# Graph transformer layer with edge aggregation, attention and top-two expert routing

A Trainium2 kernel in raw Bass, and a series of changes to it. Each change is traced through the code, then its result is given.

The kernel works on 49 row tiles of 128 nodes, taken in seven chunks of seven, with one instruction stream per engine. GpSimd gathers normalised rows through a 14-slot `ring`, TensorE turns each group of four into a window sum with a selection matrix, and VectorE adds the windows to `aggT`. The same streams carry key/value attention, the gate, and an expert phase of `NS` tiles in which `w1_sb`, `w2_sb`, `xg` and `yo` alternate between two buffers. Rows are scattered by slot to `xs`, expert results are picked back from `ys`, and a last normalisation writes `out`. Semaphores order everything across engines; those in `LEADERS` start at `LEAD` = 14, which `wait` adds to the awaited count, and drains or semaphore waits separate dependent VectorE steps.

## The inputs

The reference program's inputs, by name, type and shape:

~~~text
x: float32 [6250, 256]
src: int32 [106250]
dst: int32 [106250]
edge_weight: float32 [106250]
L0_gnn_weight: float32 [256, 256]
L0_mix_Wqkv: float32 [1536, 256]
L0_mix_Wout: float32 [256, 512]
L0_mix_bout: float32 [256]
L0_ffn_gate_w: float32 [256, 16]
L0_ffn_gate_b: float32 [16]
L0_ffn_w1: float32 [16, 256, 512]
L0_ffn_b1: float32 [16, 512]
L0_ffn_w2: float32 [16, 512, 256]
L0_ffn_b2: float32 [16, 256]
L0_ffn_gamma: float32 [256]
L0_ffn_beta: float32 [256]
~~~

## The kernel

This version passes the check below. Parts that the changes do not touch are left out, as marked.

~~~python
from contextlib import ExitStack
import concourse.bass as bass
from concourse import mybir
F32 = mybir.dt.float32
I32 = mybir.dt.int32
U32 = mybir.dt.uint32
ALU = mybir.AluOpType
ACT = mybir.ActivationFunctionType
AX = mybir.AxisListType
P = 128
N = 6250
D = 256
KD = D // P
CH = 7
NC = 7
NT = NC * CH
NP = NT * P
PADDED = NP - N
HEADS, DH = 8, 64
INNER = HEADS * DH
NJ = INNER // P
EPS = 1e-5
EDGES = 106250
GT = 4
BG = 2 * CH
BT = BG * GT
NB = -(-EDGES // (BT * P))
NG = NB * BG
ET = NB * BT
RING = 14
SEL = 8
W = 128
GW = 448
NW = NP // GW
E, F = 16, 512
FC = F // P
TS = 256
NS = (2 * N + E * (TS - 1)) // TS
NS += NS % 2
SLOTS = NS * TS
ZR = -(-(SLOTS + TS) // (NC * P))
XROWS = NC * ZR * P
assert NB == 2 * NC + 1 and BT % RING == 0 and BT % SEL == 0
W1ROW = KD * F + FC
W2ROW = FC * D
LEAD = BG
def gps_layer(nc, x, src, dst, first_dst, edge_w, gnn_w, wkv, wq, wout, bout, gate_w, gate_b,
              w1b, w2, b2, gamma, beta, out):
    table = nc.dram_tensor("normed_rows", (NP, D), F32, kind="Internal").ap()
    xs = nc.dram_tensor("rows_by_slot", (XROWS, D), F32, kind="Internal").ap()
    ys = nc.dram_tensor("results_by_slot", (SLOTS + TS, D), F32, kind="Internal").ap()
    with ExitStack() as ctx:
        def sb(name, shape, dt=F32):
            return ctx.enter_context(nc.sbuf_tensor(name, shape, dt))
        def sem(name):
            return ctx.enter_context(nc.semaphore(name))
        def sems(name, n):
            return [sem(f"{name}{i}") for i in range(n)]
        X2 = sb("X2", [P, NT, D])
        aggT = sb("aggT", [P, KD, NP])
        ring = sb("ring", [P, RING, D])
        S = sb("S", [P, SEL, W])
        wkv_sb = sb("wkv_sb", [P, KD, 2 * INNER])
# ... lines 64 to 66 left out
        M = sb("M", [P, KD, D])
# ... lines 68 to 75 left out
        tT = sb("tT", [P, 2, D])
        sq = sb("sq", [P, 2 * INNER])
        ks = sb("ks", [P, 2, INNER])
        vs = sb("vs", [P, 2, INNER])
# ... lines 80 to 87 left out
        gamma_b = sb("gamma_b", [P, D])
        beta_b = sb("beta_b", [P, D])
        gb_b = sb("gb_b", [P, E])
        logits = sb("logits", [P, CH, E])
        top8 = sb("top8", [P, CH, 8])
        top8_i = sb("top8_i", [P, CH, 8], U32)
        top = sb("top", [P, 2, NT])
        bn = sb("bn", [P, CH, 6])
        mv = sb("mv", [P, NT, 2])
        mvc = sb("mvc", [P, CH, 2])
        rstd = sb("rstd", [P, NT])
        nmr = sb("nmr", [P, NT])
        kv_var = sb("kv_var", [P, 2, 2 * HEADS])
        kv_r = sb("kv_r", [P, 2 * HEADS])
        kv_s = sb("kv_s", [P, 2, HEADS])
        eps_t = sb("eps_t", [P, 1])
        slot_f = sb("slot_f", [P, 2, NT + CH])
        zeros = sb("zeros", [P, D])
        prob = sb("prob", [P, 2, NT])
        sidx = sb("sidx", [P, 2, CH], I32)
        etab = sb("etab", [1, NS], I32)
        small = sb("small", [P, 160])
        flag = sb("flag", [1, 1], I32)
        idx_gen = sb("idx_gen", [P, GT], I32)
        late = aggT[:, :, :].rearrange("p k n -> p (k n)")
        at = [0]
        def take(n):
            at[0] += n
            return late[:, at[0] - n:at[0]]
        w1_sb = [take(W1ROW) for _ in range(2)]
        w2_sb = [take(W2ROW) for _ in range(2)]
# ... lines 119 to 123 left out
        R = E * NT
# ... lines 125 to 132 left out
        ps = ctx.enter_context(nc.psum_tensor("ps", [P, 8, 512], F32))
# ... lines 134 to 204 left out
        w1_in = sems("w1_in", 2)
        w2_in = sems("w2_in", 2)
        xg_in = sems("xg_in", 2)
        xg_turned = sem("xg_turned")
        xg_copied = sem("xg_copied")
        l1_done = sem("l1_done")
        relu_done = sem("relu_done")
        l2_done = sem("l2_done")
        y_done = sem("y_done")
        ys_out = sems("ys_out", 2)
        cidx_done = sem("cidx_done")
        picked = sems("picked", CH)
        y_again = sem("y_again")
        summed = sem("summed")
        f_stats = sem("f_stats")
        f_std = sem("f_std")
        f_rstd = sem("f_rstd")
        f_normed = sem("f_normed")
        f_done = sem("f_done")
        f_out = sems("f_out", CH)
        pool_past = sem("pool_past")
        dve_past = sem("dve_past")
        LEADERS = {"tensor": [group_done, gen_done, tile_turned, kv_done, dots_done, gnn_done, gate_done, y_turned,
                              mix_done, xg_turned, l1_done, l2_done],
                   "vector": [group_added, k_scaled, kv_var_done, mix_added, y_copied, logit_done, y_done, x2_done,
                              gen_added],
                   "scalar": [v_copied, kv_squared, turned_copied, xg_copied, relu_done]}
        ahead = {s for group in LEADERS.values() for s in group}
        def wait(eng, s, n):
            eng.wait_ge(s, n + LEAD if s in ahead else n)
        def start_counters(eng, names):
            for s in names:
                eng.sem_inc(s, LEAD)
        def prior(j):
            return 1 if j == 0 else 2
        def chunks(eng, first, last, body):
            with eng.Fori(first, last) as c:
                body(c)
        CONSTS = [(wkv_sb[:, :, :], wkv), (wq_sb[:, :, :], wq), (wout_sb[:, :, :], wout),
                  (gnn_sb[:, :, :], gnn_w), (ew[:, :], edge_w),
                  (gate_sb[:, :, :], gate_w), (dstrel[:, :].bitcast(I32), dst),
                  (base_i[:, :], first_dst.to_broadcast([P, NG])),
                  (bout_b[:, :], bout.to_broadcast([P, D])), (gamma_b[:, :], gamma.to_broadcast([P, D])),
                  (beta_b[:, :], beta.to_broadcast([P, D])), (gb_b[:, :], gate_b.to_broadcast([P, E]))]
        N_CONSTS = 16 * len(CONSTS)
        block = ctx.enter_context(nc.Block())
        @block.sync
        def _(sp):
            def load_x(c):
                for j in range(CH):
                    if not isinstance(c, int):
                        sp.wait_ge(x_in[j], 16 * c)
                    q = c * CH + j
                    sp.dma_start(X2[:, bass.ds(q, 1), :].rearrange("p a d -> p (a d)"),
                                 x[bass.ds(q * P, P), :]).then_inc(x_in[j], 16)
# ... lines 260 to 263 left out
            def store_table(c):
                sp.wait_ge(normed, CH * c + CH)
                sp.dma_start(table[bass.ds(c * (CH * P), CH * P), :].rearrange("(j p) d -> p j d", p=P),
                             X2[:, bass.ds(c * CH, CH), :]).then_inc(table_out, 16)
            chunks(sp, 0, NC, store_table)
            sp.wait_ge(table_out, 16 * NC)
            def load_tile(c, j, mix):
                q = c * CH + j
                wait(sp, tile_turned, q - CH + 1 + (NT if mix else 0))
                sp.dma_start(tile_in[:, j, :], table[bass.ds(q * P, P), :]).then_inc(tile_loaded[j], 16)
                if mix:
                    wait(sp, mix_added, q - CH + 1)
                    sp.dma_start(X2[:, bass.ds(q, 1), :].rearrange("p a d -> p (a d)"),
                                 x[bass.ds(q * P, P), :]).then_inc(x_again[j], 16)
            chunks(sp, 0, NC, lambda c: [load_tile(c, j, False) for j in range(CH)])
            chunks(sp, 0, NC, lambda c: [load_tile(c, j, True) for j in range(CH)])
            sp.wait_ge(flag_ready, 1)
            bad = sp.value_load(flag[0:1, 0:1], min_val=0, max_val=P)
            with sp.If(bad > 0):
                with sp.Fori(0, NG) as g:
                    wait(sp, gen_done, g * NW)
                    sp.dma_start(idx_gen[:, :], src[:, bass.ds(g * GT, GT)]).then_inc(gen_idx_in, 16)
            sp.wait_ge(slots_done, 1)
            def load_tiles(i):
                for s in range(2):
                    j = 2 * i + s
                    e = sp.value_load(etab[0:1, bass.ds(j, 1)], min_val=0, max_val=E - 1)
                    wait(sp, relu_done, j - 1)
                    sp.dma_start(w1_sb[s], w1b[bass.ds(e, 1)].rearrange("a p w -> (a p) w")).then_inc(w1_in[s], 16)
                    if isinstance(i, int):
                        if s == 0:
                            for q in range(CH):
                                sp.wait_ge(scattered[q], 32 * NC)
                    wait(sp, xg_turned, j - 1)
                    sp.dma_start(xg[s], xs[bass.ds(j * TS, TS), :].rearrange("(h p) d -> p h d", p=P)).then_inc(xg_in[s], 16)
                    wait(sp, l2_done, j - 1)
                    wait(sp, y_done, j - 1)
                    sp.dma_start(w2_sb[s], w2[bass.ds(e, 1)].rearrange("a p w -> (a p) w")).then_inc(w2_in[s], 16)
                    sp.dma_start(b2_sb[s], b2[bass.ds(e, 1), :].to_broadcast([P, D])).then_inc(w2_in[s], 16)
            load_tiles(0)
            chunks(sp, 1, NS // 2, load_tiles)
            def store_out(c):
                for j in range(CH):
                    q = c * CH + j
                    sp.wait_ge(f_done, q + 1)
                    sp.dma_start(out[bass.ds(q * P, P), :], tile_in[:, j, :]).then_inc(f_out[j], 16)
            chunks(sp, 0, NC, store_out)
            for j in range(CH):
                sp.wait_ge(f_out[j], 16 * NC)
        @block.gpsimd
        def _(pool):
# ... lines 315 to 323 left out
            pool.affine_select(out=upper[:], in_=ones[:], compare_op=ALU.is_gt, fill=0.0, base=0,
                               pattern=[[1, P]], channel_multiplier=-1).then_inc(pool_consts, 1)
            pool.iota(small[:, 128:129], [[0, 1]], base=0, channel_multiplier=1,
                      allow_small_or_imprecise_dtypes=True).then_inc(pool_consts, 1)
            pool.wait_ge(table_out, 16 * NC)
            def gather_block(b):
                for m in range(BT):
                    if m % (BT // 2) == 0:
                        pool.wait_ge(idx_in[m // (BT // 2)], 16 * (b + 1))
                    if (m - RING) // GT != (m - 1 - RING) // GT:
                        wait(pool, group_done, b * BG + (m - RING) // GT + 1)
                    if m % (BT // 2) == 0 or (m - RING) // GT != (m - 1 - RING) // GT:
                        pool.sem_inc(pool_past)
                    pool.indirect_dma_start(
                        out=ring[:, m % RING, :], out_offset=None, in_=table,
                        in_offset=bass.IndirectOffsetOnAxis(ap=idx[:, m // (BT // 2), m % (BT // 2):m % (BT // 2) + 1], axis=0),
                    ).then_inc(gathered[m % RING], 16)
            chunks(pool, 0, NB, gather_block)
            pool.wait_ge(flag_ready, 1)
            bad = pool.value_load(flag[0:1, 0:1], min_val=0, max_val=P)
            with pool.If(bad > 0):
                with pool.Fori(0, NG) as g:
                    pool.wait_ge(gen_idx_in, 16 * (g + 1))
                    wait(pool, group_done, NG)
                    pool.sem_inc(pool_past)
                    for t in range(GT):
                        pool.indirect_dma_start(
                            out=ring[:, t, :], out_offset=None, in_=table,
                            in_offset=bass.IndirectOffsetOnAxis(ap=idx_gen[:, t:t + 1], axis=0),
                        ).then_inc(gen_gathered[t], 16)
            pool.wait_ge(zero_out, 16 * (NC + 1))
            def scatter(c):
                pool.wait_ge(sidx_done, c + 1)
                for j in range(CH):
                    pool.wait_ge(row_ready, c * CH + j + 1)
                    pool.sem_inc(pool_past)
                    for k in range(2):
                        pool.indirect_dma_start(
                            out=xs, out_offset=bass.IndirectOffsetOnAxis(ap=sidx[:, k, j:j + 1], axis=0),
                            in_=tile_in[:, j, :], in_offset=None).then_inc(scattered[j], 16)
            chunks(pool, 0, NC, scatter)
            for s in range(2):
                pool.wait_ge(ys_out[s], 16 * (NS // 2))
            def pick(c):
                pool.wait_ge(cidx_done, c + 1)
                for j in range(CH):
                    wait(pool, x2_done, NT + c * CH + j - CH + 1)
                    pool.sem_inc(pool_past)
                    for k in range(2):
                        pool.indirect_dma_start(
                            out=ring[:, 2 * j + k, :], out_offset=None, in_=ys,
                            in_offset=bass.IndirectOffsetOnAxis(ap=sidx[:, k, j:j + 1], axis=0),
                        ).then_inc(picked[j], 16)
            chunks(pool, 0, NC, pick)
        @block.scalar
        def _(act):
            start_counters(act, LEADERS["scalar"])
            def load_idx(b, half):
                wait(act, group_done, (b - 1) * BG + (half + 1) * BG // 2)
                act.dma_start(idx[:, half, :], src[:, bass.ds(b * BT + half * (BT // 2), BT // 2)]).then_inc(idx_in[half], 16)
            load_idx(0, 0)
            load_idx(0, 1)
            act.wait_ge(pool_consts, 9)
            def norm_chunk(c):
                act.wait_ge(stats_done, c + 1)
                act.activation(rstd[:, bass.ds(c * CH, CH)], mv[:, bass.ds(c * CH, CH), 1], ACT.Sqrt,
                               bias=eps_t[:]).then_inc(std_done, 1)
                act.wait_ge(rstd_done, c + 1)
                for j in range(CH):
                    q = c * CH + j
                    act.activation(X2[:, bass.ds(q, 1), :], X2[:, bass.ds(q, 1), :], ACT.Identity,
                                   bias=nmr[:, bass.ds(q, 1)], scale=rstd[:, bass.ds(q, 1)]).then_inc(normed, 1)
            chunks(act, 0, NC, norm_chunk)
            def copy_turned(n, j):
                wait(act, tile_turned, n + 1)
                act.copy(tT[:, j % 2, :], tps).then_inc(turned_copied, 1)
            def kv_root(q, j):
                wait(act, kv_var_done, q + 1)
                act.activation(kv_var[:, j % 2, :], kv_var[:, j % 2, :], ACT.Sqrt, bias=eps_t[:],
                               scale=1.0 / DH).then_inc(kv_std_done, 1)
            def zero_slots(b):
                act.dma_start(xs[bass.ds(b * (ZR * P), ZR * P), :].rearrange("(p a) d -> p a d", p=P),
                              zeros[:].unsqueeze(1).to_broadcast([P, ZR, D])).then_inc(zero_out, 16)
            act.dma_start(ys[SLOTS:SLOTS + TS, :].rearrange("(p a) d -> p a d", p=P),
                          zeros[:].unsqueeze(1).to_broadcast([P, TS // P, D])).then_inc(zero_out, 16)
            def kv_tile(b, j, first):
                q = b * CH + j
# ... lines 411 to 421 left out
                wait(act, kv_var_done, q)
                act.activation(sq[:, :], wide[j % 2], ACT.Square).then_inc(kv_squared, 1)
                wait(act, dots_done, q - prior(j) + 1)
                act.copy(vs[:, j % 2, :], wide[j % 2][:, INNER:]).then_inc(v_copied, 1)
# ... lines 426 to 433 left out
            def mix_tile(b, j):
                q = b * CH + j
                if j == 4:
                    load_idx(b + NC + 1, 0)
                if j == 0:
                    load_idx(b + NC, 1)
                wait(act, mix_done, q - prior(j) + 1)
                copy_turned(NT + q, j)
# ... lines 442 to 444 left out
            def gate_chunk(c):
                for j in range(CH):
                    q = c * CH + j
                    wait(act, gnn_done, q - prior(j) + 1)
                    act.copy(aT[:, j % 2, :].rearrange("p (k n) -> p k n", k=KD),
                             aggT[:, :, bass.ds(q * P, P)]).then_inc(agg_staged, 1)
                act.wait_ge(y_stats, c + 1)
                act.activation(rstd[:, bass.ds(c * CH, CH)], mv[:, bass.ds(c * CH, CH), 1], ACT.Sqrt,
                               bias=eps_t[:]).then_inc(y_std, 1)
# ... lines 454 to 462 left out
            def rows_chunk(c):
                for j in range(CH):
                    q = c * CH + j
                    if isinstance(c, int):
                        wait(act, tile_turned, 2 * NT)
                    else:
                        act.wait_ge(scattered[j], 32 * c)
                    act.activation(tile_in[:, j, :], X2[:, bass.ds(q, 1), :], ACT.Identity,
                                   bias=nmr[:, bass.ds(q, 1)], scale=rstd[:, bass.ds(q, 1)]).then_inc(row_ready, 1)
            rows_chunk(0)
            chunks(act, 1, NC, rows_chunk)
            def xg_copy(j, s):
                wait(act, xg_turned, j + 1)
                act.copy(xgT[s], ps[:, 2 + s, :].rearrange("p (k t) -> p k t", k=KD)).then_inc(xg_copied, 1)
            def moe_act(i, last=False):
                for s in range(2):
                    j = 2 * i + s
                    wait(act, l1_done, j + 1)
                    wait(act, l2_done, j - 1)
                    for f in range(FC):
                        r = act.activation(hT[s][:, f, :], wide[s][:, f * TS:(f + 1) * TS], ACT.Relu,
                                           bias=w1_sb[s][:, KD * F + f:KD * F + f + 1])
                    r.then_inc(relu_done, 1)
                    if not (last and s == 1):
                        xg_copy(j + 1, 1 - s)
                    store_y(j - 1, 1 - s, isinstance(i, int) and i == 0 and s == 0)
            def store_y(j, s, skip=False):
                if skip:
                    return
                wait(act, y_done, j + 1)
                act.dma_start(ys[bass.ds(j * TS, TS), :].rearrange("(h p) d -> p h d", p=P), yo[s]).then_inc(ys_out[s], 16)
            xg_copy(0, 0)
            moe_act(0)
            chunks(act, 1, NS // 2 - 1, moe_act)
            moe_act(NS // 2 - 1, last=True)
            store_y(NS - 1, 1)
            def out_chunk(c):
                for j in range(CH):
                    q = c * CH + j
                    if isinstance(c, int):
                        act.wait_ge(scattered[j], 32 * NC)
                    else:
                        act.wait_ge(f_out[j], 16 * c)
                    act.activation(tile_in[:, j, :], X2[:, bass.ds(q, 1), :], ACT.Identity,
                                   bias=nmr[:, bass.ds(q, 1)], scale=rstd[:, bass.ds(q, 1)]).then_inc(y_again, 1)
                act.wait_ge(f_stats, c + 1)
                act.activation(small[:, 8:8 + CH], small[:, 16:16 + CH], ACT.Sqrt, bias=eps_t[:]).then_inc(f_std, 1)
                act.wait_ge(f_rstd, c + 1)
                for j in range(CH):
                    act.activation(tile_in[:, j, :], tile_in[:, j, :], ACT.Identity,
                                   bias=small[:, 32 + j:33 + j], scale=small[:, 24 + j:25 + j]).then_inc(f_normed, 1)
            out_chunk(0)
            chunks(act, 1, NC, out_chunk)
        @block.vector
        def _(dve):
            start_counters(dve, LEADERS["vector"])
            def stats_chunk(c):
                for j in range(CH):
                    dve.wait_ge(x_in[j], 16 * (c + 1))
                    dve.sem_inc(dve_past)
                    dve.bn_stats(bn[:, j, :], X2[:, bass.ds(c * CH + j, 1), :].rearrange("p a d -> p (a d)"))
                dve.drain()
                for j in range(CH):
                    dve.bn_aggr(mvc[:, j, :], bn[:, j, :])
                dve.drain()
                dve.tensor_copy(mv[:, bass.ds(c * CH, CH), :], mvc[:, :, :]).then_inc(stats_done, 1)
                dve.wait_ge(std_done, c + 1)
                cols = bass.ds(c * CH, CH)
                dve.reciprocal(rstd[:, cols], rstd[:, cols])
                dve.drain()
                dve.scalar_tensor_tensor(out=nmr[:, cols], in0=mv[:, cols, 0], scalar=-1.0, in1=rstd[:, cols],
                                         op0=ALU.mult, op1=ALU.mult).then_inc(rstd_done, 1)
            chunks(dve, 0, NC, stats_chunk)
            dve.wait_ge(consts_in, N_CONSTS)
            dve.wait_ge(pool_consts, 9)
# ... lines 538 to 542 left out
            dve.tensor_copy(base_i[:], base_f[:])
            d3 = dstrel[:, :].rearrange("p (g t) -> p g t", t=GT)
            dve.tensor_tensor(d3, d3, base_f[:, :].unsqueeze(2).to_broadcast([P, NG, GT]), ALU.subtract)
            dve.drain()
            dve.tensor_reduce(small[:, 0:1], dstrel[:, :], AX.X, ALU.max)
            dve.tensor_reduce(small[:, 1:2], dstrel[:, :], AX.X, ALU.min)
            dve.drain()
            dve.tensor_scalar(small[:, 2:3], small[:, 0:1], float(W), None, ALU.is_ge)
            dve.tensor_scalar(small[:, 3:4], small[:, 1:2], 0.0, None, ALU.is_lt)
            dve.drain()
            dve.tensor_tensor(small[:, 4:5], small[:, 2:3], small[:, 3:4], ALU.max).then_inc(bad_found, 1)
            dve.wait_ge(bad_counted, 1)
            dve.tensor_copy(flag[:, :], ps[0:1, 3, 0:1]).then_inc(flag_ready, 1)
# ... lines 556 to 563 left out
            def select(b, g):
                wait(dve, group_done, b * BG + g - 1)
                for t in range(GT):
                    m = g * GT + t
                    ins = dve.tensor_scalar(S[:, m % SEL, :], iota[:, 0:W], dstrel[:, bass.ds(b * BT + m, 1)],
                                            ew[:, bass.ds(b * BT + m, 1)], ALU.is_equal, ALU.mult)
                ins.then_inc(selected, 1)
            def add_group(b, g):
                G = b * BG + g
                start = dve.value_load(base_i[0:1, bass.ds(G, 1)], min_val=0, max_val=NP - W)
                wait(dve, group_done, G + 1)
                wait(dve, group_added, G)
                win = aggT[:, :, bass.ds(start, W)]
                dve.tensor_tensor(win, win, aggps[g % 2].rearrange("p (k n) -> p k n", k=KD),
                                  ALU.add).then_inc(group_added, 1)
            def kv_stats(q, j):
                wait(dve, kv_squared, q + 1)
                dve.tensor_reduce(kv_var[:, j % 2, :], sq[:, :].rearrange("p (h d) -> p h d", d=DH), AX.X,
                                  ALU.add).then_inc(kv_var_done, 1)
            def kv_recip(q, j):
                dve.wait_ge(kv_std_done, q + 1)
                dve.reciprocal(kv_r[:, :], kv_var[:, j % 2, :]).then_inc(kv_r_done, 1)
                dve.wait_ge(kv_r_done, 2 * q + 1)
                dve.tensor_tensor(kv_s[:, j % 2, :], kv_r[:, 0:HEADS], kv_r[:, HEADS:], ALU.mult).then_inc(kv_r_done, 1)
                dve.wait_ge(kv_r_done, 2 * q + 2)
                wait(dve, dots_done, q - prior(j) + 1)
                dve.tensor_tensor(ks[:, j % 2, :].rearrange("p (h d) -> p h d", d=DH),
                                  wide[j % 2][:, 0:INNER].rearrange("p (h d) -> p h d", d=DH),
                                  kv_s[:, j % 2, :].unsqueeze(2).to_broadcast([P, HEADS, DH]),
                                  ALU.mult).then_inc(k_scaled, 1)
            def kv_step(b, j, first):
                q = b * CH + j
                head = first and j == 0
                select(b, 2 * j)
                if not head:
                    add_group(b if j else b - 1, (2 * j - 1) % BG)
                    kv_stats(q - 1, (j - 1) % CH)
                select(b, 2 * j + 1)
                add_group(b, 2 * j)
                if not head:
                    kv_recip(q - 1, (j - 1) % CH)
# ... lines 605 to 634 left out
            with dve.If(bad > 0):
                dve.memset(aggT[:, :, :], 0.0)
                dve.drain()
                with dve.Fori(0, NG) as g:
# ... lines 639 to 641 left out
                    with dve.Fori(0, NW) as v:
                        wait(dve, gen_done, g * NW + v)
                        for t in range(GT):
                            dve.tensor_scalar(Sgen[:, t, :], iota[:, :], dst_gen[:, t:t + 1],
                                              ew[:, bass.ds(g * GT + t, 1)], ALU.is_equal, ALU.mult)
                        dve.drain().then_inc(gen_selected, 1)
                        dve.tensor_scalar(dst_gen, dst_gen, float(-GW), None, ALU.add)
# ... lines 649 to 652 left out
            dve.drain().then_inc(agg_final, 1)
            def gate_chunk(c):
                for j in range(CH):
                    q = c * CH + j
                    row = X2[:, bass.ds(q, 1), :].rearrange("p a d -> p (a d)")
                    wait(dve, gnn_done, q + 1)
                    dve.tensor_tensor(row, row, wide[j % 2][:, 0:D], ALU.add).then_inc(x2_done, 1)
                    if j:
                        wait(dve, x2_done, q)
                        dve.sem_inc(dve_past)
                        dve.bn_stats(bn[:, j - 1, :], X2[:, bass.ds(q - 1, 1), :].rearrange("p a d -> p (a d)"))
                wait(dve, x2_done, c * CH + CH)
                dve.sem_inc(dve_past)
                dve.bn_stats(bn[:, CH - 1, :], X2[:, bass.ds(c * CH + CH - 1, 1), :].rearrange("p a d -> p (a d)"))
                dve.drain()
                for j in range(CH):
                    dve.bn_aggr(mvc[:, j, :], bn[:, j, :])
                dve.drain()
                dve.tensor_copy(mv[:, bass.ds(c * CH, CH), :], mvc[:, :, :]).then_inc(y_stats, 1)
                dve.wait_ge(y_std, c + 1)
                cols = bass.ds(c * CH, CH)
                dve.reciprocal(rstd[:, cols], rstd[:, cols])
                dve.drain()
                dve.scalar_tensor_tensor(out=nmr[:, cols], in0=mv[:, cols, 0], scalar=-1.0, in1=rstd[:, cols],
                                         op0=ALU.mult, op1=ALU.mult).then_inc(y_rstd, 1)
                def logit(j):
                    q = c * CH + j
                    wait(dve, gate_done, q + 1)
                    dve.tensor_tensor(logits[:, j, :], aggps[j % 2][:, 0:E], gb_b[:], ALU.add).then_inc(logit_done, 1)
# ... lines 682 to 762 left out
            for k in range(2):
                dve.tensor_scalar(small[:, 132 + k:133 + k], dummy, float(k), None, ALU.add)
            dve.drain()
            for k in range(2):
                dve.tensor_tensor(small[:, 134 + k:135 + k], small[:, 132 + k:133 + k], pad, ALU.mult)
            dve.drain()
            for k in range(2):
                dve.tensor_tensor(slot_f[:, k, NT - 1:NT], slot_f[:, k, NT - 1:NT], small[:, 134 + k:135 + k], ALU.add)
            jj = top[:, :, :].rearrange("p a b -> p (a b)")[0:1, 0:NS]
            dve.tensor_tensor(cmp_t[0:1], iota[0:1, 0:NS].unsqueeze(2).to_broadcast([1, NS, E]),
                              aend[0:1].unsqueeze(1).to_broadcast([1, NS, E]), ALU.is_ge)
            dve.drain()
            dve.tensor_reduce(jj, cmp_t[0:1], AX.X, ALU.add)
            dve.drain()
            dve.tensor_scalar(etab[:, :], jj, float(E - 1), None, ALU.min)
            dve.wait_ge(exp_done, 1)
            dve.tensor_scalar(prob[:, 0, :], prob[:, 1, :], 1.0, None, ALU.add)
            dve.drain()
            dve.reciprocal(prob[:, 0, :], prob[:, 0, :])
            dve.drain()
            dve.tensor_tensor(prob[:, 1, :], prob[:, 1, :], prob[:, 0, :], ALU.mult)
            dve.drain().then_inc(slots_done, 1)
            def slots_chunk(c):
                if not isinstance(c, int):
                    for j in range(CH):
                        dve.wait_ge(scattered[j], 32 * c)
                dve.tensor_copy(sidx[:, :, :], slot_f[:, :, bass.ds(c * CH, CH)]).then_inc(sidx_done, 1)
            slots_chunk(0)
            chunks(dve, 1, NC, slots_chunk)
            def moe_y(j, s, skip=False):
                if skip:
                    return
                wait(dve, l2_done, j + 1)
                dve.wait_ge(w2_in[s], 32 * (j // 2 + 1) if isinstance(j, int) else 16 * (j + 2 - s))
                dve.tensor_tensor(yo[s], aggps_y[s], b2_sb[s].unsqueeze(1).to_broadcast([P, 2, D]), ALU.add).then_inc(y_done, 1)
            aggps_y = [ps[:, i, :].rearrange("p (h d) -> p h d", h=2) for i in range(2)]
            def moe_dve(i):
                for s in range(2):
                    if not isinstance(i, int):
                        dve.wait_ge(ys_out[s], 16 * i)
                    moe_y(2 * i + s, s)
            moe_dve(0)
            chunks(dve, 1, NS // 2, moe_dve)
            for j in range(CH):
                dve.wait_ge(scattered[j], 32 * NC)
            dve.tensor_copy(sidx[:, :, :], slot_f[:, :, 0:CH]).then_inc(cidx_done, 1)
            def out_chunk(c):
# ... lines 810 to 818 left out
                                                       scalar=prob[:, k, bass.ds(q, 1)], in1=tile_in[:, j, :],
                                                       op0=ALU.mult, op1=ALU.add)
                        if k == 1:
                            ins.then_inc(x2_done, 1)
                    dve.drain()
                for j in range(CH):
                    dve.bn_stats(bn[:, j, :], tile_in[:, j, :])
                dve.drain()
                for j in range(CH):
                    dve.bn_aggr(mvc[:, j, :], bn[:, j, :])
                dve.drain()
                dve.tensor_copy(small[:, 16:16 + CH], mvc[:, :, 1])
                dve.drain().then_inc(f_stats, 1)
                dve.wait_ge(f_std, c + 1)
                dve.reciprocal(small[:, 24:24 + CH], small[:, 8:8 + CH])
                dve.drain()
                dve.scalar_tensor_tensor(out=small[:, 32:32 + CH], in0=mvc[:, :, 0], scalar=-1.0,
                                         in1=small[:, 24:24 + CH], op0=ALU.mult, op1=ALU.mult).then_inc(f_rstd, 1)
                for j in range(CH):
                    row = X2[:, bass.ds(c * CH + j, 1), :].rearrange("p a d -> p (a d)")
                    dve.tensor_tensor(row, row, beta_b[:], ALU.add)
                for j in range(CH):
                    dve.wait_ge(f_normed, c * CH + j + 1)
                    dve.tensor_tensor(tile_in[:, j, :], tile_in[:, j, :], gamma_b[:], ALU.mult)
                dve.drain()
                for j in range(CH):
# ... lines 845 to 848 left out
        def _(pe):
            start_counters(pe, LEADERS["tensor"])
            def edge_group(b, g):
                pe.wait_ge(selected, b * BG + g + 1)
                wait(pe, group_added, b * BG + g - 1)
                for t in range(GT):
                    m = g * GT + t
                    pe.wait_ge(gathered[m % RING], 16 * (b * (BT // RING) + m // RING + 1))
                    for f in range(KD):
                        mm = pe.matmul(aggps[g % 2][:, f * W:(f + 1) * W], ring[:, m % RING, f * P:(f + 1) * P],
                                       S[:, m % SEL, :], start=(t == 0 and f == 0), stop=(t == GT - 1),
                                       skip_group_check=True)
                mm.then_inc(group_done, 1)
            def turn(n, c, j, passes):
                pe.wait_ge(tile_loaded[j], 16 * (c + 1 + passes * NC))
                wait(pe, turned_copied, n)
                for k in range(KD):
                    mm = pe.transpose(tps[:, k * P:(k + 1) * P], tile_in[:, j, k * P:(k + 1) * P], ident[:])
                mm.then_inc(tile_turned, 1)
            def kv_mm(q, j):
                wait(pe, turned_copied, q + 1)
                wait(pe, k_scaled, q - prior(j) + 1)
                wait(pe, v_copied, q - prior(j) + 1)
                for h in range(2):
                    for k in range(KD):
                        mm = pe.matmul(wide[j % 2][:, h * 512:(h + 1) * 512], tT[:, j % 2, k * P:(k + 1) * P],
                                       wkv_sb[:, k, h * 512:(h + 1) * 512], start=(k == 0), stop=(k == KD - 1))
                mm.then_inc(kv_done, 1)
            def dots(q, j, first):
                wait(pe, k_scaled, q + 1)
                wait(pe, v_copied, q + 1)
                for a in range(NJ):
                    mm = pe.matmul(dotps[:, a, :], vs[:, j % 2, a * P:(a + 1) * P], ks[:, j % 2, a * P:(a + 1) * P],
                                   start=(first and a == 0), stop=False, skip_group_check=True)
                mm.then_inc(dots_done, 1)
            def kv_step(b, j, first):
                q = b * CH + j
                edge_group(b, 2 * j)
                turn(q, b, j, 0)
                edge_group(b, 2 * j + 1)
                kv_mm(q, j)
                if not (first and j == 0):
                    dots(q - 1, (j - 1) % CH, first and j == 1)
            pe.wait_ge(pool_consts, 9)
            pe.wait_ge(bad_found, 1)
            pe.matmul(ps[:, 3, 0:1], ones[:], small[:, 4:5], start=True, stop=True).then_inc(bad_counted, 1)
            pe.wait_ge(dve_consts, 1)
            for j in range(CH):
# ... lines 897 to 910 left out
            def mix_step(b0, j):
                q = b0 * CH + j
                edge_group(b0 + NC, 2 * j)
                turn(NT + q, b0, j, 1)
                edge_group(b0 + NC, 2 * j + 1)
                wait(pe, turned_copied, NT + q + 1)
                wait(pe, mix_added, q - prior(j) + 1)
                for k in range(KD):
                    mm = pe.matmul(wide[j % 2][:, 0:D], tT[:, j % 2, k * P:(k + 1) * P], M[:, k, :],
                                   start=(k == 0), stop=(k == KD - 1))
                mm.then_inc(mix_done, 1)
            chunks(pe, 0, NC, lambda b: [mix_step(b, j) for j in range(CH)])
            for g in range(BG):
                edge_group(NB - 1, g)
            wait(pe, mix_added, NT)
            pe.wait_ge(flag_ready, 1)
            bad = pe.value_load(flag[0:1, 0:1], min_val=0, max_val=P)
            with pe.If(bad > 0):
                with pe.Fori(0, NG) as g:
                    with pe.Fori(0, NW) as v:
                        for t in range(GT):
                            pe.wait_ge(gen_gathered[t], 16 * (g + 1))
                        pe.wait_ge(gen_selected, g * NW + v + 1)
                        wait(pe, gen_added, g * NW + v)
                        for t in range(GT):
                            for f in range(KD):
                                mm = pe.matmul(ps[:, 4 + f, 0:GW], ring[:, t, f * P:(f + 1) * P], Sgen[:, t, :],
                                               start=(t == 0), stop=(t == GT - 1), skip_group_check=True)
                        mm.then_inc(gen_done, 1)
            def gate_chunk(c):
                for j in range(CH):
# ... lines 942 to 948 left out
                def gate(j):
                    q = c * CH + j
                    wait(pe, y_copied, q + 1)
                    wait(pe, logit_done, q - prior(j) + 1)
                    for k in range(KD):
                        mm = pe.matmul(aggps[j % 2][:, 0:96], tT[:, j % 2, k * P:(k + 1) * P], gate_sb[:, k, :],
                                       start=(k == 0), stop=(k == KD - 1))
                    mm.then_inc(gate_done, 1)
# ... lines 957 to 973 left out
            def xg_turn(j, s):
                pe.wait_ge(xg_in[s], 16 * (j // 2 + 1) if isinstance(j, int) else 8 * (j + 2 - s))
                wait(pe, xg_copied, j - 1)
                for h in range(2):
                    for k in range(KD):
                        mm = pe.transpose(ps[:, 2 + s, k * TS + h * P:k * TS + (h + 1) * P],
                                          xg[s][:, h, k * P:(k + 1) * P], ident[:])
                mm.then_inc(xg_turned, 1)
            def layer1(j, s):
                wait(pe, xg_copied, j + 1)
                wait(pe, relu_done, j - 1)
                pe.wait_ge(w1_in[s], 16 * (j // 2 + 1) if isinstance(j, int) else 8 * (j + 2 - s))
                for f in range(FC):
                    for k in range(KD):
                        mm = pe.matmul(wide[s][:, f * TS:(f + 1) * TS],
                                       w1_sb[s][:, k * F + f * P:k * F + (f + 1) * P], xgT[s][:, k, :],
                                       start=(k == 0), stop=(k == KD - 1))
                mm.then_inc(l1_done, 1)
            def layer2(j, s):
                wait(pe, relu_done, j + 1)
                wait(pe, y_done, j - 1)
                pe.wait_ge(w2_in[s], 32 * (j // 2 + 1) if isinstance(j, int) else 16 * (j + 2 - s))
                for h in range(2):
                    for f in range(FC):
                        mm = pe.matmul(ps[:, s, h * D:(h + 1) * D], hT[s][:, f, h * P:(h + 1) * P],
                                       w2_sb[s][:, f * D:(f + 1) * D], start=(f == 0), stop=(f == FC - 1))
                mm.then_inc(l2_done, 1)
            def moe(i, last=False):
                for s in range(2):
                    j = 2 * i + s
                    layer1(j, s)
                    if not (last and s == 1):
                        xg_turn(j + 1, 1 - s)
                    if not (isinstance(i, int) and i == 0 and s == 0):
                        layer2(j - 1, 1 - s)
# ... lines 1009 to 1013 left out
def kernel(x, src, dst, edge_weight, L0_gnn_weight, L0_mix_Wqkv, L0_mix_Wout, L0_mix_bout,
# ... lines 1015 to 1019 left out
    def pad(a, n, value):
        a = np.asarray(a)
        return np.concatenate([a, np.full((n - len(a),) + a.shape[1:], value, a.dtype)])
    def by_partition(w):
        w = np.asarray(w)
        return np.ascontiguousarray(w.reshape(-1, P, w.shape[1]).transpose(1, 0, 2))
# ... lines 1026 to 1049 left out
    for name, a in arrays.items():
        a = np.ascontiguousarray(a)
        feed[f"in_{name}"] = a
        args[name] = nc.dram_tensor(f"in_{name}", a.shape, mybir.dt.from_np(a.dtype), kind="ExternalInput").ap()
    args["out"] = nc.dram_tensor("result", (NP, D), F32, kind="ExternalOutput").ap()
# ... lines 1055 to 1058 left out
~~~

## The check

Each version is built for the chip and then run in the instruction-level simulator with its race detector on. The run must end, and the outputs must be finite and agree with the reference within bounds. A version can fail by a data race (a PSUM bank conflict among them), a semaphore race, a deadlock, NaN or inf, wrong values, a read of memory that it has not written, or a refusal by the build. The simulator fills memory that was never written with NaN and refuses most reads of bytes that still belong to an earlier tile.

## Change 1, to the kernel above

~~~diff
--- before.py
+++ after.py
@@ -485,12 +485,21 @@
                     r.then_inc(relu_done, 1)
                     if not (last and s == 1):
                         xg_copy(j + 1, 1 - s)
-                    store_y(j - 1, 1 - s, isinstance(i, int) and i == 0 and s == 0)
-            def store_y(j, s, skip=False):
-                if skip:
-                    return
+                    if not (isinstance(i, int) and j == 0):
+                        store_y(j - 1, 1 - s)
+                    if not (last and s == 1):
+                        load_w2(j + 1, 1 - s)
+            def load_w2(j, s):
+                e = act.value_load(etab[0:1, bass.ds(j, 1)], min_val=0, max_val=E - 1)
+                wait(act, l2_done, j - 1)
+                wait(act, y_done, j - 1)
+                act.dma_start(w2_sb[s], w2[bass.ds(e, 1)].rearrange("a p w -> (a p) w")).then_inc(w2_in[s], 16)
+                act.dma_start(b2_sb[s], b2[bass.ds(e, 1), :].to_broadcast([P, D])).then_inc(w2_in[s], 16)
+            def store_y(j, s):
                 wait(act, y_done, j + 1)
                 act.dma_start(ys[bass.ds(j * TS, TS), :].rearrange("(h p) d -> p h d", p=P), yo[s]).then_inc(ys_out[s], 16)
+            act.wait_ge(slots_done, 1)
+            load_w2(0, 0)
             xg_copy(0, 0)
             moe_act(0)
             chunks(act, 1, NS // 2 - 1, moe_act)
~~~

This change adds a `load_w2` function on the scalar queue that loads `w2_sb` and `b2_sb` for each tile, leaves `load_tiles` as printed, and drops the `skip` argument of `store_y`. Two things are to be checked: whether the increments of `w2_in` per tile match the counts awaited in `layer2` and `moe_y`, and whether each `w2_sb[s]` is written only while nothing else uses it.

For each tile `load_tiles` issues one copy to `w2_sb[s]` and one to `b2_sb[s]`, each adding 16 to `w2_in[s]`. `load_w2` issues the same pair for the same tiles, so a tile adds 64. `layer2` and `moe_y` await `32 * (j // 2 + 1)`, or `16 * (j + 2 - s)` in the loop, which is 32 per tile. Tile 0 alone brings `w2_in[0]` to 64, the count awaited for tile 2, so on a chip tile 2 could read old weights.

`w2_sb[0]` is cut from `late`, a view of `aggT`. After `slots_done`, ACT issues `load_w2(0, 0)`; its waits ask `l2_done` and `y_done` for 13, and both start at 14. SP reaches its own tile-0 copy behind `scattered` with the same two waits. Neither stream waits for `w2_in[0]`, and the Trainium skill (DMA: Bandwidth & Descriptors) lets only a waited completion semaphore order two DMAs. Two unordered writes of `aggT` at tile 0 are a data race, met before any tile-2 read.

Verdict: it fails with a data race.

Result: the version failed with a data race.

~~~text
RaceCondition: Single-core race (core 0)
WRITE(aggT) without proper synchronization with prior op WRITE(aggT) that updates w2_in0 to 16, but this WRITE only waited on w2_in0 >= 0. Both are SDMA packets (numbered per (queue, engine) ring, over the whole run, in the order their producers registered them): prior is packets on HWDGE queue of Activation (qActDynamicHW) engines 0,1,2,3,4,5,6,7,8,9,10,11,12,13,14,15 (#38 on engine 0); current is packets on HWDGE queue of SP (qSPDynamicHW) engines 0,1,2,3,4,5,6,7,8,9,10,11,12,13,14,15 (#217 on engine 0): different DMA queues, and nothing but a waited semaphore orders packets across queues. R [cut]
[cut]
~~~

## Change 2, to the kernel above

~~~diff
--- before.py
+++ after.py
@@ -523,9 +523,8 @@
                     dve.bn_stats(bn[:, j, :], X2[:, bass.ds(c * CH + j, 1), :].rearrange("p a d -> p (a d)"))
                 dve.drain()
                 for j in range(CH):
-                    dve.bn_aggr(mvc[:, j, :], bn[:, j, :])
-                dve.drain()
-                dve.tensor_copy(mv[:, bass.ds(c * CH, CH), :], mvc[:, :, :]).then_inc(stats_done, 1)
+                    dve.bn_aggr(mv[:, bass.ds(c * CH + j, 1), :].rearrange("p a d -> p (a d)"), bn[:, j, :])
+                dve.drain().then_inc(stats_done, 1)
                 dve.wait_ge(std_done, c + 1)
                 cols = bass.ds(c * CH, CH)
                 dve.reciprocal(rstd[:, cols], rstd[:, cols])
@@ -659,10 +658,8 @@
                     dve.tensor_tensor(row, row, wide[j % 2][:, 0:D], ALU.add).then_inc(x2_done, 1)
                     if j:
                         wait(dve, x2_done, q)
-                        dve.sem_inc(dve_past)
                         dve.bn_stats(bn[:, j - 1, :], X2[:, bass.ds(q - 1, 1), :].rearrange("p a d -> p (a d)"))
                 wait(dve, x2_done, c * CH + CH)
-                dve.sem_inc(dve_past)
                 dve.bn_stats(bn[:, CH - 1, :], X2[:, bass.ds(c * CH + CH - 1, 1), :].rearrange("p a d -> p (a d)"))
                 dve.drain()
                 for j in range(CH):
~~~

This change lets `bn_aggr` in `stats_chunk` write `mv` directly, moves the `stats_done` increment to a drain, and removes two `dve_past` increments from `gate_chunk`. Two things are to be checked: whether `stats_done` rises only after every `bn_aggr` write to `mv` has landed, and whether each `bn_stats` in `gate_chunk` reads its `X2` row after the add that wrote it.

In `stats_chunk` seven `bn_aggr` instructions each write the two columns `mv[:, bass.ds(c * CH + j, 1), :]`, 14 values per partition and chunk. Behind them stands `dve.drain().then_inc(stats_done, 1)`. The Trainium skill (PSUM — Partial Sum Buffer) states that a drain waits for its engine to go fully idle, so an increment on it serves as a barrier. Count c + 1 therefore follows all seven writes. ACT's `Sqrt` waits for c + 1, and the `scalar_tensor_tensor` that reads the means stands behind the same drain.

In `gate_chunk` the add to row tile q raises `x2_done` by one when it completes. The semaphore starts at 14, and `wait(dve, x2_done, q)` asks for 14 + q. VectorE's queue is strict FIFO, so that count means tiles 0 to q - 1 are added, and `bn_stats` reads tile q - 1. The closing wait asks for 14 + 7c + 7, which covers tile 7c + 6. Both waits stay in front of their `bn_stats`; the removed `dve_past` increments stood after them and held nothing back.

Verdict: it passes the check.

Result: the version passed the check.

## Change 3, on top of change 2

~~~diff
--- before.py
+++ after.py
@@ -48,7 +48,7 @@
               w1b, w2, b2, gamma, beta, out):
     table = nc.dram_tensor("normed_rows", (NP, D), F32, kind="Internal").ap()
     xs = nc.dram_tensor("rows_by_slot", (XROWS, D), F32, kind="Internal").ap()
-    ys = nc.dram_tensor("results_by_slot", (SLOTS + TS, D), F32, kind="Internal").ap()
+    ys = nc.dram_tensor("results_by_slot", (XROWS, D), F32, kind="Internal").ap()
     with ExitStack() as ctx:
         def sb(name, shape, dt=F32):
             return ctx.enter_context(nc.sbuf_tensor(name, shape, dt))
@@ -94,7 +94,6 @@
         top = sb("top", [P, 2, NT])
         bn = sb("bn", [P, CH, 6])
         mv = sb("mv", [P, NT, 2])
-        mvc = sb("mvc", [P, CH, 2])
         rstd = sb("rstd", [P, NT])
         nmr = sb("nmr", [P, NT])
         kv_var = sb("kv_var", [P, 2, 2 * HEADS])
@@ -222,8 +221,6 @@
         f_normed = sem("f_normed")
         f_done = sem("f_done")
         f_out = sems("f_out", CH)
-        pool_past = sem("pool_past")
-        dve_past = sem("dve_past")
         LEADERS = {"tensor": [group_done, gen_done, tile_turned, kv_done, dots_done, gnn_done, gate_done, y_turned,
                               mix_done, xg_turned, l1_done, l2_done],
                    "vector": [group_added, k_scaled, kv_var_done, mix_added, y_copied, logit_done, y_done, x2_done,
@@ -330,10 +327,10 @@
                 for m in range(BT):
                     if m % (BT // 2) == 0:
                         pool.wait_ge(idx_in[m // (BT // 2)], 16 * (b + 1))
-                    if (m - RING) // GT != (m - 1 - RING) // GT:
+                    if (m - RING) % GT == 0 or m == 0:
                         wait(pool, group_done, b * BG + (m - RING) // GT + 1)
-                    if m % (BT // 2) == 0 or (m - RING) // GT != (m - 1 - RING) // GT:
-                        pool.sem_inc(pool_past)
+                    elif (m - RING) // GT != (m - 1 - RING) // GT:
+                        wait(pool, group_done, b * BG + (m - RING) // GT + 1)
                     pool.indirect_dma_start(
                         out=ring[:, m % RING, :], out_offset=None, in_=table,
                         in_offset=bass.IndirectOffsetOnAxis(ap=idx[:, m // (BT // 2), m % (BT // 2):m % (BT // 2) + 1], axis=0),
@@ -345,7 +342,6 @@
                 with pool.Fori(0, NG) as g:
                     pool.wait_ge(gen_idx_in, 16 * (g + 1))
                     wait(pool, group_done, NG)
-                    pool.sem_inc(pool_past)
                     for t in range(GT):
                         pool.indirect_dma_start(
                             out=ring[:, t, :], out_offset=None, in_=table,
@@ -356,7 +352,6 @@
                 pool.wait_ge(sidx_done, c + 1)
                 for j in range(CH):
                     pool.wait_ge(row_ready, c * CH + j + 1)
-                    pool.sem_inc(pool_past)
                     for k in range(2):
                         pool.indirect_dma_start(
                             out=xs, out_offset=bass.IndirectOffsetOnAxis(ap=sidx[:, k, j:j + 1], axis=0),
@@ -368,7 +363,6 @@
                 pool.wait_ge(cidx_done, c + 1)
                 for j in range(CH):
                     wait(pool, x2_done, NT + c * CH + j - CH + 1)
-                    pool.sem_inc(pool_past)
                     for k in range(2):
                         pool.indirect_dma_start(
                             out=ring[:, 2 * j + k, :], out_offset=None, in_=ys,
@@ -519,7 +513,6 @@
             def stats_chunk(c):
                 for j in range(CH):
                     dve.wait_ge(x_in[j], 16 * (c + 1))
-                    dve.sem_inc(dve_past)
                     dve.bn_stats(bn[:, j, :], X2[:, bass.ds(c * CH + j, 1), :].rearrange("p a d -> p (a d)"))
                 dve.drain()
                 for j in range(CH):
@@ -663,9 +656,8 @@
                 dve.bn_stats(bn[:, CH - 1, :], X2[:, bass.ds(c * CH + CH - 1, 1), :].rearrange("p a d -> p (a d)"))
                 dve.drain()
                 for j in range(CH):
-                    dve.bn_aggr(mvc[:, j, :], bn[:, j, :])
-                dve.drain()
-                dve.tensor_copy(mv[:, bass.ds(c * CH, CH), :], mvc[:, :, :]).then_inc(y_stats, 1)
+                    dve.bn_aggr(mv[:, bass.ds(c * CH + j, 1), :].rearrange("p a d -> p (a d)"), bn[:, j, :])
+                dve.drain().then_inc(y_stats, 1)
                 dve.wait_ge(y_std, c + 1)
                 cols = bass.ds(c * CH, CH)
                 dve.reciprocal(rstd[:, cols], rstd[:, cols])
@@ -822,14 +814,15 @@
                     dve.bn_stats(bn[:, j, :], tile_in[:, j, :])
                 dve.drain()
                 for j in range(CH):
-                    dve.bn_aggr(mvc[:, j, :], bn[:, j, :])
-                dve.drain()
-                dve.tensor_copy(small[:, 16:16 + CH], mvc[:, :, 1])
+                    dve.bn_aggr(sq[:, 2 * j:2 * j + 2], bn[:, j, :])
+                dve.drain()
+                mvs = sq[:, 0:2 * CH].rearrange("p (j s) -> p j s", s=2)
+                dve.tensor_copy(small[:, 16:16 + CH], mvs[:, :, 1])
                 dve.drain().then_inc(f_stats, 1)
                 dve.wait_ge(f_std, c + 1)
                 dve.reciprocal(small[:, 24:24 + CH], small[:, 8:8 + CH])
                 dve.drain()
-                dve.scalar_tensor_tensor(out=small[:, 32:32 + CH], in0=mvc[:, :, 0], scalar=-1.0,
+                dve.scalar_tensor_tensor(out=small[:, 32:32 + CH], in0=mvs[:, :, 0], scalar=-1.0,
                                          in1=small[:, 24:24 + CH], op0=ALU.mult, op1=ALU.mult).then_inc(f_rstd, 1)
                 for j in range(CH):
                     row = X2[:, bass.ds(c * CH + j, 1), :].rearrange("p a d -> p (a d)")
@@ -924,9 +917,9 @@
             bad = pe.value_load(flag[0:1, 0:1], min_val=0, max_val=P)
             with pe.If(bad > 0):
                 with pe.Fori(0, NG) as g:
+                    for t in range(GT):
+                        pe.wait_ge(gen_gathered[t], 16 * (g + 1))
                     with pe.Fori(0, NW) as v:
-                        for t in range(GT):
-                            pe.wait_ge(gen_gathered[t], 16 * (g + 1))
                         pe.wait_ge(gen_selected, g * NW + v + 1)
                         wait(pe, gen_added, g * NW + v)
                         for t in range(GT):
~~~

This change removes `mvc`, `pool_past` and `dve_past`, puts the final statistics in `sq`, enlarges `ys`, rewrites the wait conditions in `gather_block`, and hoists the `gen_gathered` waits. Two things are to be checked: whether the remaining waits hold each `indirect_dma_start` until its indices and its buffer are ready, and whether `sq` is free of other accesses when `out_chunk` writes it.

`gather_block` keeps its `idx_in` waits at m = 0 and 28. `(m - RING) // GT` changes exactly where `(m - RING) % GT == 0`, so the `elif` never fires and the group waits stay at m = 2, 6, ..., 54. The added one at m = 0 asks for 14b - 3 groups; slot 0 last held tile 56b - 14, of group 14b - 4, so it is satisfiable and sufficient. `scatter`, `pick` and the fallback keep their waits, which the Trainium skill (DMA: Bandwidth & Descriptors) places on the issuing sequencer before dispatch. The hoisted `gen_gathered` count depends on g alone. `ys` grows from 16640 to 17024 rows, while the indices still come from `slot_f`.

ACT writes `sq` by `ACT.Square`, ahead of `rows_chunk` in its FIFO. `row_ready` gates the scatters, and VectorE awaits `scattered[j]` at 224 for all seven j before `out_chunk`. VectorE's own reads of `sq` in `kv_stats` end before the drain ahead of `bn_aggr`. In `gate_chunk`, `y_stats` rises from a drain behind the writes to `mv`.

Verdict: it passes the check.

Result: the version passed the check.

## Change 4, to the kernel above

~~~diff
--- before.py
+++ after.py
@@ -288,18 +288,12 @@
                 for s in range(2):
                     j = 2 * i + s
                     e = sp.value_load(etab[0:1, bass.ds(j, 1)], min_val=0, max_val=E - 1)
+                    wait(sp, xg_turned, j - 1)
+                    sp.dma_start(xg[s], xs[bass.ds(j * TS, TS), :].rearrange("(h p) d -> p h d", p=P)).then_inc(xg_in[s], 16)
                     wait(sp, relu_done, j - 1)
                     sp.dma_start(w1_sb[s], w1b[bass.ds(e, 1)].rearrange("a p w -> (a p) w")).then_inc(w1_in[s], 16)
-                    if isinstance(i, int):
-                        if s == 0:
-                            for q in range(CH):
-                                sp.wait_ge(scattered[q], 32 * NC)
-                    wait(sp, xg_turned, j - 1)
-                    sp.dma_start(xg[s], xs[bass.ds(j * TS, TS), :].rearrange("(h p) d -> p h d", p=P)).then_inc(xg_in[s], 16)
-                    wait(sp, l2_done, j - 1)
-                    wait(sp, y_done, j - 1)
-                    sp.dma_start(w2_sb[s], w2[bass.ds(e, 1)].rearrange("a p w -> (a p) w")).then_inc(w2_in[s], 16)
-                    sp.dma_start(b2_sb[s], b2[bass.ds(e, 1), :].to_broadcast([P, D])).then_inc(w2_in[s], 16)
+            for q in range(CH):
+                sp.wait_ge(scattered[q], 32 * NC)
             load_tiles(0)
             chunks(sp, 1, NS // 2, load_tiles)
             def store_out(c):
@@ -485,12 +479,21 @@
                     r.then_inc(relu_done, 1)
                     if not (last and s == 1):
                         xg_copy(j + 1, 1 - s)
-                    store_y(j - 1, 1 - s, isinstance(i, int) and i == 0 and s == 0)
-            def store_y(j, s, skip=False):
-                if skip:
-                    return
+                    if not (isinstance(i, int) and j == 0):
+                        store_y(j - 1, 1 - s)
+                    if not (last and s == 1):
+                        load_w2(j + 1, 1 - s)
+            def load_w2(j, s):
+                e = act.value_load(etab[0:1, bass.ds(j, 1)], min_val=0, max_val=E - 1)
+                wait(act, l2_done, j - 1)
+                wait(act, y_done, j - 1)
+                act.dma_start(w2_sb[s], w2[bass.ds(e, 1)].rearrange("a p w -> (a p) w")).then_inc(w2_in[s], 16)
+                act.dma_start(b2_sb[s], b2[bass.ds(e, 1), :].to_broadcast([P, D])).then_inc(w2_in[s], 16)
+            def store_y(j, s):
                 wait(act, y_done, j + 1)
                 act.dma_start(ys[bass.ds(j * TS, TS), :].rearrange("(h p) d -> p h d", p=P), yo[s]).then_inc(ys_out[s], 16)
+            act.wait_ge(slots_done, 1)
+            load_w2(0, 0)
             xg_copy(0, 0)
             moe_act(0)
             chunks(act, 1, NS // 2 - 1, moe_act)
~~~

This change moves the `w2_sb` and `b2_sb` loads from `load_tiles` to a scalar-queue `load_w2`, issues `xg` before `w1_sb`, and puts the `scattered` waits ahead of `load_tiles`. Two things are to be checked: whether the new order of waits on both queues lets every engine advance, and whether `load_w2` overwrites `w2_sb[s]` and `b2_sb[s]` only after their last readers finish.

At step j ACT does the Relu, `xg_copy(j + 1, 1 - s)`, `store_y(j - 1, 1 - s)`, then `load_w2(j + 1, 1 - s)`. The copy needs PE's `xg_turn(j + 1)`, which follows `layer1(j)` and needs an `xg` load that SP holds for turn j - 1 and queues behind the tile-j `w1_sb` load, held for the Relu of tile j - 2. The store needs `moe_y(j - 1)`, hence `layer2(j - 1)`, whose weights ACT requested at step j - 2, or before step 0 for tile 0. Each wait points to work already issued or not dependent on it, so no circle forms. SP's seven `scattered` waits depend on `rows_chunk`, which ACT issues before the expert phase, and they precede every read of `xs`.

`load_w2(j, s)` waits for `l2_done` and `y_done` at 14 + j - 1, reached when `layer2(j - 2)` has read `w2_sb[s]` and `moe_y(j - 2)` has read `b2_sb[s]`. It adds 32 per tile, matching `32 * (j // 2 + 1)`. The first load follows `slots_done`. VectorE reaches that only after seven `y_std` counts, each raised by an ACT `Sqrt` queued behind the `aggT` copies, so the bytes under `late` are free.

Verdict: it passes the check.

Result: the version passed the check.

## Change 5, to the kernel above

~~~diff
--- before.py
+++ after.py
@@ -769,6 +769,7 @@
             for k in range(2):
                 dve.tensor_tensor(slot_f[:, k, NT - 1:NT], slot_f[:, k, NT - 1:NT], small[:, 134 + k:135 + k], ALU.add)
             jj = top[:, :, :].rearrange("p a b -> p (a b)")[0:1, 0:NS]
+            dve.drain()
             dve.tensor_tensor(cmp_t[0:1], iota[0:1, 0:NS].unsqueeze(2).to_broadcast([1, NS, E]),
                               aend[0:1].unsqueeze(1).to_broadcast([1, NS, E]), ALU.is_ge)
             dve.drain()
@@ -825,14 +826,15 @@
                     dve.bn_stats(bn[:, j, :], tile_in[:, j, :])
                 dve.drain()
                 for j in range(CH):
-                    dve.bn_aggr(mvc[:, j, :], bn[:, j, :])
-                dve.drain()
-                dve.tensor_copy(small[:, 16:16 + CH], mvc[:, :, 1])
+                    dve.bn_aggr(sq[:, 2 * j:2 * j + 2], bn[:, j, :])
+                dve.drain()
+                mvs = sq[:, 0:2 * CH].rearrange("p (j s) -> p j s", s=2)
+                dve.tensor_copy(small[:, 16:16 + CH], mvs[:, :, 1])
                 dve.drain().then_inc(f_stats, 1)
                 dve.wait_ge(f_std, c + 1)
                 dve.reciprocal(small[:, 24:24 + CH], small[:, 8:8 + CH])
                 dve.drain()
-                dve.scalar_tensor_tensor(out=small[:, 32:32 + CH], in0=mvc[:, :, 0], scalar=-1.0,
+                dve.scalar_tensor_tensor(out=small[:, 32:32 + CH], in0=mvs[:, :, 0], scalar=-1.0,
                                          in1=small[:, 24:24 + CH], op0=ALU.mult, op1=ALU.mult).then_inc(f_rstd, 1)
                 for j in range(CH):
                     row = X2[:, bass.ds(c * CH + j, 1), :].rearrange("p a d -> p (a d)")
~~~

This change adds a drain before the `cmp_t` comparison and makes `out_chunk` keep its `bn_aggr` results in the first columns of `sq`, viewed as `mvs`, in place of `mvc`. Two things are to be checked: whether no other access to `sq` is outstanding when `out_chunk` writes it, and whether `mvs` still holds the same chunk's statistics when `scalar_tensor_tensor` reads it.

`sq` has 1024 columns per partition; ACT fills it with `ACT.Square` in `kv_tile` and VectorE reads it with `tensor_reduce` in `kv_stats`. In ACT's strict FIFO the squares come ahead of `rows_chunk`, whose activations raise `row_ready`. The scatters wait on `row_ready`, and VectorE waits for `scattered[j]` at 32 * 7 = 224 on all seven semaphores before `out_chunk`. The `dve.drain()` between `bn_stats` and `bn_aggr` leaves no VectorE read of `sq` pending. The 14 columns are therefore free when `bn_aggr` writes them.

`bn_aggr` puts the mean of tile j in column 2j and the variance in column 2j + 1, and `mvs` views them as seven pairs. A drain precedes the variance copy to `small[:, 16:16 + CH]`. Until `f_std`, ACT's `out_chunk` writes `tile_in` and `small[:, 8:8 + CH]`. The next chunk's `bn_aggr` stands behind `scalar_tensor_tensor` on VectorE's queue, with drains between, so the means read belong to the same chunk. The drain before `cmp_t` waits only for earlier VectorE work.

Verdict: it passes the check.

Result: the version passed the check.

## Change 6, on top of change 5

~~~diff
--- before.py
+++ after.py
@@ -834,7 +834,7 @@
                 dve.wait_ge(f_std, c + 1)
                 dve.reciprocal(small[:, 24:24 + CH], small[:, 8:8 + CH])
                 dve.drain()
-                dve.scalar_tensor_tensor(out=small[:, 32:32 + CH], in0=mvs[:, :, 0], scalar=-1.0,
+                dve.scalar_tensor_tensor(out=small[:, 32:32 + CH], in0=mvc[:, :, 0], scalar=-1.0,
                                          in1=small[:, 24:24 + CH], op0=ALU.mult, op1=ALU.mult).then_inc(f_rstd, 1)
                 for j in range(CH):
                     row = X2[:, bass.ds(c * CH + j, 1), :].rearrange("p a d -> p (a d)")
~~~

This change makes the `scalar_tensor_tensor` in `out_chunk` that fills `small[:, 32:32 + CH]` take its means from `mvc` in place of `mvs`. Two things are to be checked: whether `small[:, 24:24 + CH]` is complete when that instruction reads it, and whether `mvc[:, :, 0]` holds at that point the means of the rows of `tile_in` in the current chunk.

`dve.reciprocal(small[:, 24:24 + CH], small[:, 8:8 + CH])` follows the wait for `f_std` at c + 1, and a `dve.drain()` stands between it and `scalar_tensor_tensor`. The seven reciprocals are complete when that instruction reads them, so the scale used later is right.

In the version it starts from, `out_chunk` runs `dve.bn_aggr(sq[:, 2 * j:2 * j + 2], bn[:, j, :])`, so the means of `tile_in` go to `sq`. `mvc` is filled by `bn_aggr` in `stats_chunk` and then in `gate_chunk`, whose seventh trip, c = 6, leaves the means of `X2` row tiles 42 to 48. Every trip of `out_chunk` reads those same seven columns. `tile_in` holds something else: normalised `X2` plus expert rows weighted by `prob`.

ACT then applies `scale=small[:, 24 + j:25 + j]` with `bias=small[:, 32 + j:33 + j]`. Each row is shifted by (true mean - stale mean) times its reciprocal deviation, and `gamma_b` multiplies the shift. `mvc` was written, so the outputs stay finite, but in all seven chunks they are centred on the wrong means.

Verdict: it gives wrong values.

Result: the version gave wrong values.

~~~text
output 0 (6250, 256): relative error 4.187e-02 (under 2e-2 is asked for); farthest at (1646, 205): -3.195657730102539 for -3.8266282081604004
~~~
